# A change to a kernel

A Trainium2 kernel in Tile. Each change is traced through the code before it is run; then its result is given, and at the end why.

## The reference

~~~python
import numpy as np
import jax
import jax.numpy as jnp
def _softmax(x, axis=-1):
    return jax.nn.softmax(x, axis=axis)
def _gelu(x):
    return jax.nn.gelu(x, approximate=True)
def _silu(x):
    return jax.nn.silu(x)
def _sigmoid(x):
    return jax.nn.sigmoid(x)
def _layernorm(x, axis=-1, eps=1e-05):
    m = jnp.mean(x, axis=axis, keepdims=True)
    v = jnp.var(x, axis=axis, keepdims=True)
    return (x - m) / jnp.sqrt(v + eps)
def _scatter_add(tgt, idx, src, axis=0):
    return tgt.at[idx].add(src)
def _segment_sum(src, seg, n):
    return jax.ops.segment_sum(src, seg, n)
kernel_name = 'mk_cond_resid_d1_seqx_r2_f87d8e'
def setup_inputs(seed: int=0):
    np.random.seed(seed)
    _w = jnp.asarray
    def _rec_inputs():
        import jax
        import jax.numpy as jnp
        _rk = jax.random.key(seed)
        x = -7.109e-05 + 0.9999 * jax.random.normal(jax.random.fold_in(_rk, 1), (128, 128, 1024), jnp.float32)
        _lenS = 128 - jax.random.randint(jax.random.fold_in(_rk, 7), (128,), 0, max(1, 128 // 4) + 1, jnp.int32)
        _lenS2 = 128 - jax.random.randint(jax.random.fold_in(_rk, 8), (128,), 0, max(1, 128 // 4) + 1, jnp.int32)
        itok_B_0_7 = jax.random.randint(jax.random.fold_in(_rk, 11), (128,), 0, 8, jnp.int32)
        return (x, itok_B_0_7)
    x, itok_B_0_7 = _rec_inputs()
    def _L0_cond_setup():
        import jax, jax.numpy as jnp
        import numpy as np
        B, C, D, T, N_SUBJECTS = (128, 128, 128, 1024, 8)
        key = jax.random.key(seed)
        kx, ks, kw = jax.random.split(key, 3)
        x = jax.random.normal(kx, (B, C, T), dtype=jnp.float32)
        subjects = jax.random.randint(ks, (B,), 0, N_SUBJECTS, dtype=jnp.int64)
        weights = jax.random.normal(kw, (N_SUBJECTS, C, D), dtype=jnp.float32) * (1.0 / C ** 0.5)
        return {'x': x, 'subjects': subjects, 'weights': weights}
    _L0_cond_all = _L0_cond_setup()
    _L0_cond_in = {k: v for k, v in _L0_cond_all.items() if k in ('weights',)}
    del _L0_cond_all
    return {'x': x, 'itok_B_0_7': itok_B_0_7, 'L0_cond_weights': _L0_cond_in['weights']}
def reference(x, itok_B_0_7, L0_cond_weights):
    import jax
    import jax.numpy as jnp
    def _L0_cond_ref(x, subjects, weights):
        import jax, jax.numpy as jnp
        import numpy as np
        B, C, D, T, N_SUBJECTS = (128, 128, 128, 1024, 8)
        w = weights[subjects]
        out = jnp.einsum('bct,bcd->bdt', x, w)
        return out
    x = x + _L0_cond_ref(x, itok_B_0_7, L0_cond_weights)
    return x
_drawn_inputs = setup_inputs
def setup_inputs(seed=0):
    import zlib
    import numpy as np
    out = dict(_drawn_inputs(seed))
    spreads = {}
    factors = {}
    for name, (base, spread) in spreads.items():
        noise = np.random.default_rng([zlib.crc32(name.encode()), seed]).standard_normal(out[name].shape)
        drawn = base * np.exp(spread * noise) if base else spread * noise
        out[name] = jnp.asarray(drawn.astype(out[name].dtype))
    for name, factor in factors.items():
        out[name] = (out[name] * factor).astype(out[name].dtype)
    return out
~~~

## The kernel

This version passes the check below.

~~~python
from contextlib import ExitStack
import concourse.bass as bass
import concourse.tile as tile
from concourse import mybir
from concourse._compat import with_exitstack
F32 = mybir.dt.float32
I32 = mybir.dt.int32
ALU = mybir.AluOpType
G = 2
H = 2
N = 512
SLOTS = 12
W_SLOTS = 4
P_SLOTS = 2
R = 16
DMA = 16
IDLE = 3
ROWS = 4
QUEUES = {mybir.EngineType.SP: "qSPDynamicHW", mybir.EngineType.Activation: "qActDynamicHW"}
def transfer(nc, engine, out, in_):
    later, nc._always_lower_symbolic_ap = nc._always_lower_symbolic_ap, False
    ins, outs = engine.lower_ap_dma(in_), engine.lower_ap_dma(out)
    nc._always_lower_symbolic_ap = later
    return engine.add_instruction(
        mybir.InstDMACopy(
            name=nc.get_next_instruction_name(),
            engine=engine.engine,
            ins=ins,
            outs=outs,
            mode="Copy",
            cce_op=ALU.bypass,
            queue=QUEUES[engine.engine],
        )
    )
@with_exitstack
def kernel_body(
    ctx: ExitStack,
    tc: tile.TileContext,
    x: bass.AP,
    subjects: bass.AP,
    weights: bass.AP,
    out: bass.AP,
):
    nc = tc.nc
    B, C, T = x.shape
    S, _, D = weights.shape
    NT = B // (G * H)
    def sbuf(name, *shape, dtype=F32):
        return ctx.enter_context(nc.sbuf_tensor(name, list(shape), dtype)).ap()
    given, near, wrap, index = (
        sbuf(name, 1, B, dtype=I32) for name in ("given", "near", "wrap", "index")
    )
    w_all = sbuf("w_all", C, S, D)
    ws = [sbuf(f"w{i}", C, 1, D) for i in range(W_SLOTS)]
    zeros = sbuf("zeros", C, N)
    xs = [sbuf(f"x{i}", C, H * G, T) for i in range(SLOTS)]
    ps = [
        ctx.enter_context(nc.psum_tensor(f"ps{i}", [D, G, T], F32)).ap() for i in range(P_SLOTS)
    ]
    s_given = tc.alloc_semaphore("s_given")
    s_wall = tc.alloc_semaphore("s_wall")
    s_index = tc.alloc_semaphore("s_index")
    s_zeros = tc.alloc_semaphore("s_zeros")
    s_copied = tc.alloc_semaphore("s_copied")
    s_product = tc.alloc_semaphore("s_product")
    s_added = tc.alloc_semaphore("s_added")
    s_pair = [[tc.alloc_semaphore(f"s_pair{i}_{h}") for h in range(H)] for i in range(SLOTS)]
    s_first = tc.alloc_semaphore("s_first")
    def emptied(i, h):
        turns = i // SLOTS
        return (DMA * G + (DMA if h == H - 1 else 0)) * turns
    def loaded(i, q):
        h = q // G
        return s_pair[i % SLOTS][h], emptied(i, h) + DMA * G
    def load(engine, i, q):
        k, h = i % SLOTS, q // G
        transfer(
            nc,
            engine,
            xs[k][:, q, :],
            x[i * H * G + q].rearrange("(a r) t -> a (r t)", r=ROWS),
        ).then_inc(s_pair[k][h], DMA)
    def store(i, q0, q1):
        k, b = i % SLOTS, i * H * G
        transfer(
            nc,
            nc.sync,
            out[b + q0 : b + q1].rearrange("g d t -> d g t"),
            xs[k][:, q0:q1, :].rearrange("d (o g) t -> d o (g t)", g=min(G, q1 - q0)),
        ).then_inc(s_first if i == 0 and q1 == G else s_pair[k][(q1 - 1) // G], DMA)
    with tc.tile_critical():
        nc.sync.dma_start(given, subjects.rearrange("(o b) -> o b", o=1)).then_inc(s_given, DMA)
        nc.vector.memset(zeros, 0.0).then_inc(s_zeros, 1)
        nc.tensor.wait_ge(s_zeros, 1)
        for _ in range(IDLE):
            nc.tensor.matmul(
                ps[P_SLOTS - 1][:, G - 1, :N], zeros[:, :D], zeros, start=True, stop=True
            )
        nc.vector.wait_ge(s_given, DMA)
        nc.vector.tensor_scalar(near, given, -S, S - 1, ALU.max, ALU.min).then_inc(s_index, 1)
        nc.vector.wait_ge(s_index, 1)
        nc.vector.tensor_scalar(wrap, near, 0, S, ALU.is_lt, ALU.mult).then_inc(s_index, 1)
        nc.vector.wait_ge(s_index, 2)
        nc.vector.tensor_tensor(index, near, wrap, ALU.add).then_inc(s_index, 1)
        nc.gpsimd.wait_ge(s_index, 3)
        nc.scalar.dma_start(w_all, weights.rearrange("s c d -> c s d")).then_inc(s_wall, DMA)
        for i in range(NT):
            k = i % SLOTS
            if i == SLOTS:
                nc.scalar.wait_ge(s_first, DMA)
            if i >= SLOTS:
                nc.scalar.wait_ge(s_pair[k][H - 1], emptied(i, H - 1))
            for q in range(H * G):
                load(nc.scalar, i, q)
        for j in range(NT * H):
            i, q0, q1 = j // H, j % H * G, (j % H + 1) * G
            k = i % SLOTS
            p = ps[j % P_SLOTS]
            ahead = j < P_SLOTS
            if ahead:
                nc.tensor.wait_ge(*loaded(i, q0))
            for q in range(q0, q1):
                b = i * H * G + q
                if b % R == 0:
                    _, subject = nc.values_load_multi_w_load_instructions(
                        index[0:1, b : b + R],
                        engines=[mybir.EngineType.Pool],
                        min_val=0,
                        max_val=S - 1,
                        skip_runtime_bounds_check_because="the index is clamped on the chip above",
                    )
                if b == 0:
                    nc.gpsimd.wait_ge(s_wall, DMA)
                if not ahead and q == q0:
                    nc.gpsimd.wait_ge(s_added, j - P_SLOTS + 1)
                copy = nc.gpsimd.tensor_copy(
                    ws[b % W_SLOTS], w_all[:, bass.ds(subject[b % R], 1), :]
                )
                if not ahead and q == q0:
                    copy.wait_op(*loaded(i, q0), "sem-ge")
            copy.then_inc(s_copied, 1)
            nc.tensor.wait_ge(s_copied, j + 1)
            for q in range(q0, q1):
                for t in range(0, T, N):
                    mm = nc.tensor.matmul(
                        p[:, q % G, t : t + N],
                        ws[(i * H * G + q) % W_SLOTS][:, 0, :],
                        xs[k][:, q, t : t + N],
                        start=True,
                        stop=True,
                    )
            mm.then_inc(s_product, 1)
            mine = xs[k][:, q0:q1, :]
            nc.vector.wait_ge(s_product, j + 1)
            nc.vector.tensor_tensor(
                mine, p, mine, ALU.add
            ).then_inc(s_added, 1)
            if i == 0 or q1 == H * G or i == NT - 1:
                nc.sync.wait_ge(s_added, j + 1)
                store(i, q0 if i in (0, NT - 1) else 0, q1 - (b == B - 1))
    with tc.tile_critical() as waits:
        for i in range(NT - SLOTS, NT):
            nc.scalar.wait_ge(s_pair[i % SLOTS][H - 1], emptied(i + SLOTS, H - 1))
        nc.scalar.wait_ge(s_pair[(NT - 1) % SLOTS][0], emptied(NT - 1 + SLOTS, 0) + DMA)
    last = nc.sync.dma_start(out[B - 1], xs[(NT - 1) % SLOTS][:, H * G - 1, :])
    tc.add_manual_dep(
        last.ins,
        waits.name,
        mybir.DependencyInfo(mybir.DependencyClass.NoSync, mybir.DependencyReason.SCHED_ONLY),
        reason="the end of the program waits for it",
    )
_INS = ["x", "itok_B_0_7", "L0_cond_weights"]
_OUTS = [((128, 128, 1024), "float32")]
def kernel(**inputs):
    import numpy as _np
    import concourse.bacc as _bacc
    import concourse.tile as _tile
    from concourse import mybir as _mybir
    from concourse.bass_utils import run_bass_kernel_spmd as _run
    nc = _bacc.Bacc("TRN2", target_bir_lowering=False, num_devices=1)
    arrays, args = {}, []
    for name in _INS:
        a = _np.ascontiguousarray(inputs[name])
        arrays[f"in_{name}_dram"] = a
        args.append(nc.dram_tensor(f"in_{name}_dram", a.shape, _mybir.dt.from_np(a.dtype), kind="ExternalInput").ap())
    for i, (shape, dtype) in enumerate(_OUTS):
        dt = _mybir.dt.from_np(_np.dtype(dtype))
        args.append(nc.dram_tensor(f"out_{i}_dram", shape, dt, kind="ExternalOutput").ap())
    with _tile.TileContext(nc) as tc:
        kernel_body(tc, *args)
    r = _run(nc, [arrays], core_ids=[0])
    return r.results[0]["out_0_dram"]
~~~

## The check

Each version is built for the chip and then run in the instruction-level simulator with its race detector on. The run must end, and the outputs must be finite and agree with the reference within bounds. A version can fail by a data race, a semaphore race, a deadlock, NaN or inf, wrong values, a read of memory that it has not written, or a refusal by the build. The simulator fills memory that was never written with NaN and refuses most reads of bytes that still belong to an earlier tile. Tile gives a tile its slot at its first write; tiles of one tag take their slots in the order in which the code first writes them, while other ready work may be reordered; a deadlock over slots is found when the kernel is built. The race detector takes semaphore waits and drains, with what follows from them, as order. Queue order serves between TensorE's matmuls and transposes, except in the row-tile case below; on another engine it does not order a compute instruction's write after an earlier compute instruction's read, whatever the distance. It also counts as data races, when nothing orders them, two engines on one PSUM bank and 32-partition quadrant, reads included; two matmuls from different row tiles of one tiling mode into one bank and quadrant; and two Pool instructions in which different Q7 cores both read or both write the same 16 partitions, the cores being counted from each operand's start partition. A wait on an engine's compute instruction covers its earlier compute instructions. Most reads of SBUF or PSUM bytes last written under another tensor's name are refused, padding included.

## Change 1, to the kernel above

~~~diff
--- before.py
+++ after.py
@@ -16,6 +16,9 @@
 DMA = 16
 IDLE = 3
 ROWS = 4
+SPARE = (6, 1, 4)
+SPARED = (16, 48)
+SPARED_BITS = 0x5C
 QUEUES = {mybir.EngineType.SP: "qSPDynamicHW", mybir.EngineType.Activation: "qActDynamicHW"}
 def transfer(nc, engine, out, in_):
     later, nc._always_lower_symbolic_ap = nc._always_lower_symbolic_ap, False
@@ -50,6 +53,8 @@
     given, near, wrap, index = (
         sbuf(name, 1, B, dtype=I32) for name in ("given", "near", "wrap", "index")
     )
+    rows = sbuf("rows", C, 1, dtype=I32)
+    mark = sbuf("mark", C, 1, dtype=I32)
     w_all = sbuf("w_all", C, S, D)
     ws = [sbuf(f"w{i}", C, 1, D) for i in range(W_SLOTS)]
     zeros = sbuf("zeros", C, N)
@@ -65,6 +70,9 @@
     s_product = tc.alloc_semaphore("s_product")
     s_added = tc.alloc_semaphore("s_added")
     s_pair = [[tc.alloc_semaphore(f"s_pair{i}_{h}") for h in range(H)] for i in range(SLOTS)]
+    s_rows = tc.alloc_semaphore("s_rows")
+    s_gathered = tc.alloc_semaphore("s_gathered")
+    s_spared = tc.alloc_semaphore("s_spared")
     s_first = tc.alloc_semaphore("s_first")
     def emptied(i, h):
         turns = i // SLOTS
@@ -80,6 +88,22 @@
             xs[k][:, q, :],
             x[i * H * G + q].rearrange("(a r) t -> a (r t)", r=ROWS),
         ).then_inc(s_pair[k][h], DMA)
+    def load_spared(engine, i, q):
+        k, h = i % SLOTS, q // G
+        for p, landed in zip(SPARED, (s_pair[k][h], s_spared)):
+            transfer(nc, engine, xs[k][p : p + 4, q, :], x[i * H * G + q, p : p + 4, :]).then_inc(
+                landed, DMA
+            )
+    def gather(i, q):
+        nc.gpsimd.wait_ge(s_rows, 4)
+        nc.gpsimd.indirect_dma_start(
+            xs[i % SLOTS][:, q, :],
+            None,
+            x.rearrange("b c t -> (b c) t"),
+            bass.IndirectOffsetOnAxis(ap=rows, axis=0),
+            bounds_check=B * C - 1,
+            oob_is_err=False,
+        ).then_inc(s_gathered, DMA)
     def store(i, q0, q1):
         k, b = i % SLOTS, i * H * G
         transfer(
@@ -102,6 +126,15 @@
         nc.vector.tensor_scalar(wrap, near, 0, S, ALU.is_lt, ALU.mult).then_inc(s_index, 1)
         nc.vector.wait_ge(s_index, 2)
         nc.vector.tensor_tensor(index, near, wrap, ALU.add).then_inc(s_index, 1)
+        nc.gpsimd.iota(rows, [[0, 1]], base=(SPARE[0] * H * G + SPARE[1]) * C, channel_multiplier=1).then_inc(
+            s_rows, 1
+        )
+        nc.vector.wait_ge(s_rows, 1)
+        nc.vector.tensor_scalar(mark, rows, SPARED_BITS, None, ALU.bitwise_and).then_inc(s_rows, 1)
+        nc.vector.wait_ge(s_rows, 2)
+        nc.vector.tensor_scalar(mark, mark, SPARED[0], B * C, ALU.is_equal, ALU.mult).then_inc(s_rows, 1)
+        nc.vector.wait_ge(s_rows, 3)
+        nc.vector.tensor_tensor(rows, rows, mark, ALU.add).then_inc(s_rows, 1)
         nc.gpsimd.wait_ge(s_index, 3)
         nc.scalar.dma_start(w_all, weights.rearrange("s c d -> c s d")).then_inc(s_wall, DMA)
         for i in range(NT):
@@ -111,7 +144,7 @@
             if i >= SLOTS:
                 nc.scalar.wait_ge(s_pair[k][H - 1], emptied(i, H - 1))
             for q in range(H * G):
-                load(nc.scalar, i, q)
+                (load_spared if (i, q) == SPARE[:2] else load)(nc.scalar, i, q)
         for j in range(NT * H):
             i, q0, q1 = j // H, j % H * G, (j % H + 1) * G
             k = i % SLOTS
@@ -131,6 +164,9 @@
                     )
                 if b == 0:
                     nc.gpsimd.wait_ge(s_wall, DMA)
+                if (i, q) == SPARE[:2]:
+                    nc.gpsimd.wait_ge(s_gathered, DMA)
+                    nc.gpsimd.wait_ge(s_spared, DMA)
                 if not ahead and q == q0:
                     nc.gpsimd.wait_ge(s_added, j - P_SLOTS + 1)
                 copy = nc.gpsimd.tensor_copy(
@@ -139,6 +175,8 @@
                 if not ahead and q == q0:
                     copy.wait_op(*loaded(i, q0), "sem-ge")
             copy.then_inc(s_copied, 1)
+            if j == SPARE[2]:
+                gather(*SPARE[:2])
             nc.tensor.wait_ge(s_copied, j + 1)
             for q in range(q0, q1):
                 for t in range(0, T, N):
~~~

### Trace

**Step 1. The hunks.**
- Constants: `SPARE = (6, 1, 4)` (tile 6, q 1, trip j = 4), `SPARED = (16, 48)`, `SPARED_BITS = 0x5C`.
- New SBUF tensors `rows` and `mark`, `[128, 1]` int32.
- New semaphores `s_rows`, `s_gathered`, `s_spared`.
- `load_spared`: two four-partition DMAs into `xs[k]`, on `s_pair[k][h]` and `s_spared`.
- `gather`: an indirect DMA from GpSimd into `xs[6][:, 1, :]`, indexed by `rows`, on `s_gathered`.
- An `iota` and three VectorE instructions build `rows`.
- The load loop calls `load_spared` for (6, 1).
- GpSimd waits on `s_gathered` and `s_spared` at (6, 1).
- `gather` is issued at j = 4.

**Step 2. Values in `rows`.** The base is (6·4 + 1)·128 = 3200, so `rows[p] = 3200 + p`, which is row p of batch 25 in `(b c) t`. 3200 = 0xC80 has its low seven bits clear, so the AND gives `p & 0x5C`. 0x5C = 0b1011100 keeps bits 6, 4, 3, 2 and frees bits 5, 1, 0. Equality with 16 holds for p = 16..19 and 48..51. Samples:
- p = 15: 12, unmarked, index 3215.
- p = 16: 16, marked, 3216 + 16384 = 19600.
- p = 20: 20, unmarked.
- p = 51: 0b0110011 & 0x5C = 16, marked.
- p = 80: 80, unmarked.
- p = 127: index 3327.

`bounds_check=B * C - 1` is 16383, so the eight marked indices lie above it and the other 120 lie within it. All values are below 2^24 and stay exact in the fp32 ALU.

**Step 3. Do the two loads cover exactly the marked partitions?** `load_spared` writes `xs[6][16:20, 1, :]` from `x[25, 16:20, :]` and `xs[6][48:52, 1, :]` from `x[25, 48:52, :]`. These are the marked partitions, with matching source rows. If the gather skips those indices under `oob_is_err=False`, the union covers all 128 partitions once and the values equal the old load's.

**Step 4. The `s_rows` chain.** The `iota` brings it to 1. VectorE waits for 1, 2 and 3 before each dependent instruction and ends at 4. The last instruction overwrites `rows`, which the AND read; the wait for 3 covers that read. `gather` starts with `wait_ge(s_rows, 4)`. Each value has a single producer. `mark` and `rows` are written in full before their first reads, and both inputs of the `tensor_tensor` start at partition 0. `iota` writes SBUF from GpSimd, which is legal. GpSimd's `iota` precedes its `wait_ge(s_index, 3)` and needs nothing, so no cycle forms.

**Step 5. Counts on `s_pair[6][0]`.** On turn 0, the q = 0 load adds 16 and the partition 16..19 load adds 16, giving 32 = `emptied(6, 0) + DMA * G`. The wait at j = 12 is met only by both completing, since tile 18's loads stand behind `wait_ge(s_pair[6][1], 48)`. That value needs tile 6's store, and `store(6, 0, 4)` increments `s_pair[6][1]`. For tile 18, `emptied(18, 0)` = 32 and its loaded value is 64; for tile 30 it is 96. These are unchanged, because `load_spared` adds one increment of 16 there, as `load` did. `s_spared` and `s_gathered` each have one DMA and one wait for 16.

**Step 6. Are the readers of `xs[6][:, 1, :]` ordered after all three writers?** At j = 12: i = 6, q0 = 0, q1 = 2.
- The q = 0 copy carries `wait_op(s_pair[6][0] >= 32)`.
- Before the q = 1 copy GpSimd waits on `s_gathered` and `s_spared`.
- The q = 1 copy increments `s_copied` to 13, and a wait on it covers the earlier copy.
- TensorE runs `wait_ge(s_copied, 13)` before the matmuls on both q.
- VectorE follows through `s_product` 13, and the store through `s_added` 14.

Every reader is behind all three DMAs. The slot's reuse by tile 18 follows the store, so it is behind the gather as well.

**Step 7. Deadlock.** The gather is issued on GpSimd after the copies of j = 4 and waited for at j = 12 on the same queue. VectorE builds `rows` before its loop. ScalarE issues tiles 0..11 without any wait, so `s_spared` arrives. Nothing waits in a circle. Tile 6 is the slot's first use, so no earlier reader precedes the gather.

**Step 8. Is the gather ordered against the two small loads?** The gather's destination operand is `xs[i % SLOTS][:, q, :]`, all 128 partitions of 4 KiB each, partitions 16..19 and 48..51 included. ScalarE issues the small loads with no wait, so they are not behind `s_gathered`. Before the gather GpSimd has waited on `s_index` 3, `s_wall`, `s_added` up to 3, `loaded` for j = 2..4 (`s_pair[1]`, `s_pair[2][0]`) and `s_rows` 4. None of these involves `s_pair[6][0]` or `s_spared`. Later issue on the ScalarE queue gives nothing either, as those waits concern earlier loads. The Trainium skill's page "DMA: Bandwidth & Descriptors" states that nothing orders DMAs across the engines except a completion semaphore. The gather and the small loads are therefore unordered on every schedule.

**Step 9. Do they touch the same bytes?** By operand, yes: both name partitions 16..19 and 48..51 of `xs[6][:, 1, :]`. By data, step 2 puts those eight indices out of bounds, and `oob_is_err=False` asks for no error. Whether such a row is left untouched or filled, the Trainium skill does not say, and the lines of the builder and the detector that decide it are not printed. The printed lines show two unordered DMAs whose destination access patterns overlap, kept apart only by index values computed at run time. No semaphore line closes this.

**Step 10. Remaining places.** SBUF: `xs` takes 12 · 16384 = 196608 bytes, `w_all` 4096, `ws` 2048, `zeros` 2048 and the four index rows 2048, for 206848. The two new tensors add a few bytes each, against about 212992 usable, which leaves about 6000. Three more semaphores make 35, under the 256 on the core, of which some are reserved. The indirect DMA issues from GpSimd, the engine for it, with an SBUF destination and no cast. The small loads have four partitions, so k = 4 and the full 16 still marks the landing. PSUM use is untouched.

**Step 11. Weighing.** Counts, coverage, reader order and progress all close. The one open place is steps 8 and 9. If the skipped rows count as unwritten by the gather, the version passes with correct values. If the gather counts as writing its declared destination, or fills the skipped rows, it is a write against a write with `load_spared`, met on every schedule, and the race would be reported before any wrong value. The mask matches the spared partitions exactly, which speaks for disjoint bytes, but no ordering line protects the overlap in the operands. The forecast is a data race on partitions 16..19 and 48..51 of `xs[6][:, 1, :]`, with a pass as the close alternative.

Verdict before the run: it fails with a data race (chance of passing: 42 in 100).

### Result

The version failed with a data race.

~~~text
RaceCondition: Single-core race (core 0)
WRITE(x6) without proper synchronization with prior op WRITE(x6) that updates s_pair6_0 to 32, but this WRITE only waited on s_pair6_0 >= 0. Both are SDMA packets (numbered per (queue, engine) ring, over the whole run, in the order their producers registered them): prior is packets on HWDGE queue of Activation (qActDynamicHW) engines 0,1,2,3 (#26 on engine 0); current is packets on SWDGE queue 0 (qPoolDynamic) engines 0,1,2,3,4,5,6,7,8,9,10,11,12,13,14,15 (#0 on engine 0): different DMA queues, and nothing but a waited semaphore orders packets across queues. Remedy: wait the earlier DMA's sema [cut]
Prior Instruction I-103 : ACT DMACopy out=[dt.float32@x6_set+66560:[[4096, 4], [1, 1024]]] in=[dt.float32@in_x_dram_set+3293184:[[1024, 4], [1, 1024]]] queue=qActDynamicHW mode=Copy oob_is_err=True cce_op=AluOpType.bypass single_packet=False ant_dge_precooked=False  update:S[s_pair6_0]+=16
Current Instruction I-314 :  PL DMACopy out=[dt.float32@x6_set+1024:[[4096, 128], [1, 1024]]] in=[dt.float32@in_x_dram_set:[[1024, 16384], [1, 1024]], dt.int32@rows_set:[[1, 128], [1, 1]], R[Pool_val_16383_312]] queue=qPoolDynamic mode=Copy oob_is_err=False cce_op=AluOpType.bypass single_packet=False ant_dge_precooked=False  update:S[s_gathered]+=16
~~~

## Trying a fix

Step 8 found this fault. Prior `I-103` is the ScalarE load of partitions 16..19, bringing `s_pair6_0` to 32; current `I-314` is the gather, whose output names all 128 partitions. A wait on `s_gathered` before both small loads supplies the order, covering 48..51 too.

~~~diff
--- before.py
+++ after.py
@@ -91,4 +91,5 @@
     def load_spared(engine, i, q):
         k, h = i % SLOTS, q // G
+        engine.wait_ge(s_gathered, DMA)
         for p, landed in zip(SPARED, (s_pair[k][h], s_spared)):
             transfer(nc, engine, xs[k][p : p + 4, q, :], x[i * H * G + q, p : p + 4, :]).then_inc(
~~~

ScalarE issues both small loads only after the gather's full 16, so they land last even if the gather fills skipped rows. The gather needs loads of tiles 0 to 2, queued before tile 6, so no circle forms. Counts, readers and space are unchanged. The remaining risk is how the simulator treats indices above 16383, since no printed line shows it; the full increment of `s_gathered` is likely. Chance of passing: 88 in 100.

The patched version passed the check.

The pass confirms that `engine.wait_ge(s_gathered, DMA)` orders both small loads after the gather; the patched version was not run on a chip. It leaves open what the gather does to skipped rows. The patch cures the fault and gives up an overlap: q 2 and 3 of tile 6 and all later loads queue behind the gather too. GpSimd waits for `s_pair[6][0]` at 32 and `s_spared` at 16 before `indirect_dma_start` would order the same writes the other way round, but the values would then be right only if the gather leaves the skipped rows intact. That version was not run.

## Why change 1 failed

The message gives the deciding rule: nothing but a waited semaphore orders packets across queues. The Trainium skill's page "DMA: Bandwidth & Descriptors" agrees. `I-103` writes partitions 16..19 alone, and all four are marked, so the detector counts marked rows among the gather's writes. Whether it does so from the declared destination or because the rows are filled is not printed. Before the change, one `load` filled that region on each turn of the slot, and later turns waited for the slot to empty. Change 1 was not run on a chip, and what a chip does with the skipped rows is open. If the gather left them intact, the missing order would harm nothing there; if it filled them, the loaded rows could be lost.

The trace in hindsight. Steps 8 and 9 decided it, and both hold. Step 9 left the detector's treatment of the marked indices open, and step 11 left a pass close. The result settles that those indices do not exempt the gather from the race check.

The patched version does not settle the condition in step 3, whether skipped rows stay intact, since its small loads land last either way. The message names the load on `s_pair[6][0]` alone; the load of 48..51 on `s_spared` was just as unordered by the code, and the patched version orders it too.

To carry over. When an indirect gather into SBUF and another DMA share a destination operand and only out-of-bounds indices keep their bytes apart, look for a wait on the earlier DMA's completion semaphore before the later one is issued. A wait placed before the readers does not order the two writers.
